# A change to a kernel

A Trainium2 kernel in raw Bass. Each change is traced through the code before it is run; then its result is given, and at the end why.

## The inputs

From the reference program:

~~~python
kernel_name = 'mk_seq_preln_d1_jaxref_r4_e9fa6a'
~~~

The reference program's inputs, by name, type and shape:

~~~text
L0_attn_x: float32 [2, 2048, 256]
L0_attn_Wq: float32 [256, 256]
L0_attn_bq: float32 [256]
L0_attn_Wk: float32 [256, 256]
L0_attn_bk: float32 [256]
L0_attn_Wv: float32 [256, 256]
L0_attn_bv: float32 [256]
L0_attn_Wo: float32 [256, 256]
L0_attn_bo: float32 [256]
L0_ffn_rW1: float32 [256, 512]
L0_ffn_rb1: float32 [512]
L0_ffn_rW2: float32 [512, 4]
L0_ffn_rb2: float32 [4]
L0_ffn_We1: float32 [4, 256, 1024]
L0_ffn_be1: float32 [4, 1024]
L0_ffn_We2: float32 [4, 1024, 256]
L0_ffn_be2: float32 [4, 256]
~~~

## The kernel

This version passes the check below. Parts that the changes do not touch are left out, as marked.

~~~python
# ... lines 1 to 4 stand in the diff
from concourse import mybir
F32 = mybir.dt.float32
F32R = mybir.dt.float32r
BF16 = mybir.dt.bfloat16
ALU = mybir.AluOpType
ACT = mybir.ActivationFunctionType
AXIS = mybir.AxisListType
I32 = mybir.dt.int32
U32 = mybir.dt.uint32
P = 128
BATCH, SEQ, DIM = 2, 2048, 256
HEADS = 16
HD = DIM // HEADS
TOKENS = BATCH * SEQ
TILES = TOKENS // P
BT = 4
BLOCK = BT * P
BLOCKS = TOKENS // BLOCK
BPS = SEQ // BLOCK
ST = SEQ // P
KD = DIM // P
NHEADS = BATCH * HEADS
EXPERTS, HIDDEN, RHID = 4, 1024, 512
MH = HIDDEN // P
MR = RHID // P
JUMP, LOCAL_STRENGTH, WINDOW, EPS = 0.6, 0.4, 3, 1e-10
# ... lines 31 to 45 left out
PER_TOKEN = 2
# ... lines 47 to 68 left out
def load_stack(sp, dram, which, rows, stack, n, split, signal):
    for h in range(ROW_TILES):
        toks = slice(h * SPLIT, (h + 1) * SPLIT) if split else slice(0, SEQ)
        for j, c in enumerate(rows):
# ... lines 73 to 81 left out
def project(nc, ctx, dram, keep):
    def sb(name, shape, dt=F32):
        return ctx.enter_context(nc.sbuf_tensor(name, shape, dt))
    def sem(name):
        return ctx.enter_context(nc.semaphore(name))
    x_sb, v_sb, ident, max_q, max_k = (keep[n] for n in ("x", "v", "ident", "max_q0", "max_k0"))
    w = {"q": sb("w_q", [P, KD, DIM]), "k": sb("w_k", [P, KD, DIM]), "v": keep["w_v"]}
    bias_v, xnT = keep["bias_v"], keep["xnT"]
# ... lines 90 to 97 left out
    psum = ctx.enter_context(nc.psum_tensor("psum_project", [P, 8, BLOCK], F32))
# ... lines 99 to 108 left out
    pairs = BLOCKS // 2
# ... lines 110 to 114 left out
    block = ctx.enter_context(nc.Block())
    @block.sync
    def _(sp):
# ... lines 118 to 127 left out
        for dst, src in ((bias_qk[:, 0, :], dram["bq"]), (bias_qk[:, 1, :], dram["bk"]),
                         (bias_v[:], dram["bv"].rearrange("(o f) -> o f", o=1).partition_broadcast(P)),
                         (keep["jump"][:], dram["jump"])):
# ... lines 131 to 152 left out
    @block.gpsimd
    def _(pool):
# ... lines 155 to 158 left out
        with pool.Fori(0, pairs) as i:
            for u in range(2):
                pool.wait_ge(var_ready, 2 * i + u + 1)
                nc.gpsimd.tensor_tensor(rstd[u][:], var[u][:], half[:], ALU.pow).then_inc(rstd_ready, 1)
    @block.vector
    def _(dve):
# ... lines 165 to 177 left out
        def normalise(i, u):
# ... lines 179 to 182 left out
            for t in range(BT):
                last = nc.vector.tensor_scalar(xn[u][:, t, :], x_sb[:, ds(n * BT + t, 1), :].squeeze(1),
                                               mv[u][:, t, 0:1], rstd[u][:, t:t + 1], ALU.subtract, ALU.mult)
            last.then_inc(xn_ready, 1)
        def split_qk(n, u, meanwhile):
            for j in range(QK):
# ... lines 189 to 192 left out
                nc.vector.scalar_tensor_tensor(piece[:, 1, :], ps_qk[j], bias_qk[:, j // KD, j % KD:j % KD + 1],
                                               piece[:, 0, :].bitcast(F32), ALU.add, ALU.subtract
# ... lines 195 to 208 left out
    @block.scalar
# ... lines 210 to 227 left out
    @block.tensor
# ... lines 229 to 258 left out
def attend(nc, ctx, dram, keep):
    def sb(name, shape, dt=F32):
        return ctx.enter_context(nc.sbuf_tensor(name, shape, dt))
    def sem(name):
        return ctx.enter_context(nc.semaphore(name))
    x_sb, v_sb, o_sb, ident = (keep[n] for n in ("x", "v", "o", "ident"))
    max_q = [keep["max_q0"], sb("max_q1", [STACK_ROWS, SEQ], F32R)]
    max_k = [keep["max_k0"], sb("max_k1", [STACK_ROWS, SPLIT], F32R)]
    score_q = [sb(f"score_q{u}", [STACK_ROWS, SPLIT], F32R) for u in range(2)]
    score_k = [sb(f"score_k{u}", [STACK_ROWS, SEQ], F32R) for u in range(2)]
    w_o, w_r1_hi, w_r1_lo, w_r2, b_r1 = (keep[n] for n in ("w_o", "w_r1_hi", "w_r1_lo", "w_r2", "b_r1"))
    w_v, bias_v, xnT = keep["w_v"], keep["bias_v"], keep["xnT"]
# ... lines 271 to 283 left out
    psum = ctx.enter_context(nc.psum_tensor("psum_attend", [P, 8, BLOCK], F32))
# ... lines 285 to 296 left out
    w_stored, pads_in = keep["w_stored"], keep["pads_in"]
# ... lines 298 to 315 left out
    BANKS = VB * BLOCKS
# ... lines 317 to 323 left out
    block = ctx.enter_context(nc.Block())
    @block.sync
# ... lines 326 to 369 left out
    @block.gpsimd
    def _(pool):
# ... lines 372 to 381 left out
        def stage(n, u):
            nc.gpsimd.tensor_copy(v_ones[u][:, :, 0:HD], v_sb[:, ds(n, 1), 1:ST + 1, :].squeeze(1)
                                  ).then_inc(v_in, 1)
        def add_bias(b):
            for vb in range(VB):
                pool.wait_ge(v_copied, VB * b + vb + 1)
                nc.gpsimd.tensor_tensor(v_tiles(b, vb), v_tiles(b, vb),
                                        bias_v[:].rearrange("p (o h d) -> p o h d", o=1, d=HD)
                                        .broadcast_to([P, 2, HEADS, HD]), ALU.add).then_inc(v_biased, 1)
# ... lines 391 to 393 left out
        stage(0, 0)
        pool.wait_ge(v_in, 1)
        stage(1, 1)
        with pool.Fori(BPS, BLOCKS) as b:
            add_bias(b)
        pool.wait_ge(v_biased, VB * BLOCKS)
# ... lines 400 to 402 left out
        nc.gpsimd.tensor_tensor(w_r1_lo[:], w_r1[:], w_r1_hi[:].bitcast(F32), ALU.subtract).then_inc(route_split, 1)
        pool.wait_ge(route_split, 2)
        nc.gpsimd.tensor_tensor(x_sb[:], x_sb[:], bias_o[:].unsqueeze(1).broadcast_to([P, TILES, DIM]),
                                ALU.add).then_inc(route_split, 1)
        pool.wait_ge(route_split, 3)
        def split_chunk(n):
# ... lines 409 to 412 left out
            nc.gpsimd.tensor_tensor(w_pair[:, 1, :], w_raw[:], w_pair[:, 0, :].bitcast(F32), ALU.subtract
                                    ).then_inc(w_lo, 1)
        pool.sem_inc(w_stored, 16)
        for n in range(NHEADS):
            split_chunk(n)
            if n + 2 < NHEADS:
                pool.wait_ge(pv_done, ST * (n + 1) + PV_OPEN)
                pool.wait_ge(v_in, n + 2)
                stage(n + 2, n % 2)
    @block.vector
    def _(dve):
        def maxima(g, t):
            for p in range(2):
                dve.wait_ge(m_ready, 2 * g + p + 1)
                nc.vector.tensor_reduce(part_max[:, t, p:p + 1], ps_m[p].rearrange("q b f -> q (b f)"),
                                        axis=AXIS.X, op=ALU.max).then_inc(m_read, 1)
        def split_shift(m):
            dve.wait_ge(m_read, 2 * ST * (m + 1))
            nc.vector.tensor_reduce(neg_max[:], part_max[:], axis=AXIS.X, op=ALU.max, negate=True
# ... lines 432 to 437 left out
            nc.vector.tensor_tensor(shift[:, 1, :], neg_max[:], shift[:, 0, :].bitcast(F32), ALU.subtract
                                    ).then_inc(shift_ready, 1)
        def normalise(n):
# ... lines 441 to 446 left out
            nc.vector.tensor_tensor(out, tok[:, :, :, 0:HD], inv.unsqueeze(3).broadcast_to([P, BT, BPS, HD]),
                                    ALU.mult).then_inc(tok_used, 1)
# ... lines 449 to 466 left out
    @block.scalar
    def _(act):
        act.sem_inc(pv_done, PV_OPEN)
        act.sem_inc(tok_used, 1)
        def exp(n, kb, c):
# ... lines 472 to 475 left out
            nc.scalar.activation(probs[kb % 2][:, chunk * BLOCK:(chunk + 1) * BLOCK], ps_s[j % 3], ACT.Exp,
# ... lines 477 to 516 left out
    @block.tensor
    def _(pe):
# ... lines 519 to 596 left out
                        pe.wait_ge(score_in[1 - u], 16 * STACK_DMAS * (i + 1 + u))
                        pe.wait_ge(shift_in[1 - u], 16 * SHIFT_DMAS * (i + 1 + u))
                    if more_scores:
                        scores(*nxt, 0)
                    if more_maxima:
                        maxima(g, ahead % ST, mu, 0)
                    if more_scores:
                        scores(*nxt, 1)
                        scores(*nxt, 2)
                    transposes = kb == 0 or (kb == SHIFT_AT and not (last and u))
                    if transposes:
                        pe.wait_ge(m_read, 2 * g if more_maxima else 2 * ST * NHEADS)
                        if kb == 0:
                            transpose_heads(n)
                        else:
                            transpose_shift(n + 1)
                    values(n, kb, u)
                    if more_scores:
                        scores(*nxt, 3)
                    if more_maxima:
                        if kb == 0:
                            pe.wait_ge(tok_copied, n + 1)
                        if kb == SHIFT_AT:
                            pe.wait_ge(shift_copied, n + 2)
                        maxima(g, ahead % ST, mu, 1)
# ... lines 622 to 628 stand in the diff
        return ctx.enter_context(nc.semaphore(name))
    x_sb, v_sb, o_sb, ident, jump = (keep[n] for n in ("x", "v", "o", "ident", "jump"))
    w_o, w_r1_hi, w_r1_lo, w_r2, b_r1 = (keep[n] for n in ("w_o", "w_r1_hi", "w_r1_lo", "w_r2", "b_r1"))
    chosen, table = keep["chosen"], keep["table"]
# ... lines 633 to 639 stand in the diff
    attnT = sb("attnT", [P, KD, BLOCK])
    stats = sb("stats_route", [P, BT, 6])
    mv = sb("mv_route", [P, BT, 2])
    var = sb("var_route", [P, BT])
    rstd = sb("rstd_route", [P, BT])
    xrow = [sb(f"xrow{u}", [P, BT, ROW]) for u in range(XROWS)]
    xT_hi, xT_lo = (sb(n, [P, KD, BLOCK], F32R) for n in ("route_xT_hi", "route_xT_lo"))
    rh = sb("rh", [P, MR, BLOCK])
    logitsT = sb("logitsT", [P, BLOCK])
    b_r2 = sb("b_r2", [P, EXPERTS])
    before = sb("before", [P, 2, EXPERTS, EXPERTS])
    numbers = sb("numbers", [P, 2 * EXPERTS + STEPS + 2 * MOE_TILES])
    ids = sb("ids", [P, TILES])
    counting = sb("counting", [P, 2, P])
    cuts = np.cumsum([0, EXPERTS, STEPS, MOE_TILES, EXPERTS, MOE_TILES])
# ... lines 655 to 660 stand in the diff
    rank = sb("rank", [P, BT, EXPERTS])
    mask = sb("mask", [P, BT, EXPERTS])
    pick = sb("pick", [P, PER_TOKEN, BT, EXPERTS])
    place = sb("place", [P, BT, EXPERTS])
    free_slot = sb("free_slot", [P, EXPERTS])
    picked = sb("picked", [P, PER_TOKEN, BT, EXPERTS])
    slot = sb("slot", [P, PER_TOKEN, BT])
    slot_at = [sb(f"slot_at{u}", [P, PER_TOKEN * BT], U32) for u in range(2)]
    count = sb("count", [P, EXPERTS])
    over = sb("over", [P, EXPERTS, STEPS])
    tiles_of = sb("tiles_of", [P, EXPERTS])
    earlier = sb("earlier", [P, EXPERTS, EXPERTS])
    first_tile = sb("first_tile", [P, EXPERTS])
    reached = sb("reached", [P, MOE_TILES, EXPERTS + 1])
    shift_of = sb("shift_of", [P, EXPERTS])
    by_expert = sb("by_expert", [P, MOE_TILES, EXPERTS])
    start_of = sb("start_of", [P, MOE_TILES])
    expert_of = sb("expert_of", [P, MOE_TILES])
    psum = ctx.enter_context(nc.psum_tensor("psum_route", [P, 8, BLOCK], F32))
    ps_a = [psum[:, 0, :], psum[:, 1, :]]
    ps_w = psum[:, 2:4, :]
    ps_t = psum[:, 4:6, :]
    ps_r = [psum[:, 6, :], psum[:, 7, :]]
    CELLS = BT * EXPERTS
    ps_place, ps_total = ps_a[0][:, 0:CELLS], ps_a[0][:, CELLS:CELLS + EXPERTS]
    half_set, consts_in = sem("half_set"), sem("route_consts_in")
    band_in, staged = sem("band_in"), sem("staged")
    a_ready = [sem(f"a_ready{m}") for m in range(KD)]
    a_copied = [sem(f"a_copied{m}") for m in range(KD)]
    o_ready, residual = sem("o_ready"), sem("residual")
    stat_step, var_ready, rstd_ready = sem("stat_step"), sem("route_var"), sem("route_rstd")
    xn_ready, t_ready, hi_ready, lo_ready = (sem(n) for n in ("route_xn", "route_t", "hi_ready", "lo_ready"))
    r_ready = [sem(f"r_ready{m}") for m in range(MR)]
    rh_ready = [sem(f"rh_ready{m}") for m in range(MR)]
    lg_ready, lg_copied, lg_tr, lg_read = (sem(n) for n in ("lg_ready", "lg_copied", "lg_tr", "lg_read"))
    gate_step, shifted, exp_ready, mask_ready = (sem(n) for n in ("gate_step", "shifted", "exp_ready", "mask_ready"))
# ... lines 697 to 705 stand in the diff
            return dram[name].rearrange(pattern, o=1).partition_broadcast(P)
        def load_band(i):
            if i > 0:
                sp.wait_ge(a_ready[KD - 1], i)
            sp.dma_start(band[:], dram["band"][i % BPS]).then_inc(band_in, 16)
        def store_residual(i):
            sp.wait_ge(residual, i + 1)
            sp.dma_start(dram["out"].rearrange("(n p) f -> p n f", p=P)[:, i * BT:(i + 1) * BT, :],
                         x_sb[:, i * BT:(i + 1) * BT, :]).then_inc(residual_out, 16)
        load_band(0)
        for dst, src in ((b_r2[:], all_partitions("rb2", "(o e) -> o e")),
                         (before[:], all_partitions("before", "(o c) e j -> o c e j")),
                         (numbers[:], all_partitions("numbers", "(o n) -> o n")),
                         (ids[:], dram["ids"]), (counting[:], dram["counting"])):
            sp.dma_start(dst, src).then_inc(consts_in, 16)
        for i in range(1, BLOCKS):
            load_band(i)
            store_residual(i - 1)
        sp.wait_ge(staged, BLOCKS)
        sp.dma_start(keep["w"][0][:].bitcast(F32), dram["w_split"][0:W_CHUNKS].rearrange("c p s f -> p c s f")
                     ).then_inc(first_weights, 16)
        store_residual(BLOCKS - 1)
# ... lines 728 to 743 stand in the diff
            pool.wait_ge(slot_ready, i + 1)
            for c in range(PER_TOKEN):
                for t in range(BT):
                    at = slot_at[i % 2][:, c * BT + t:c * BT + t + 1]
                    nc.gpsimd.indirect_dma_start(dram["xs"], bass.IndirectOffsetOnAxis(ap=at, axis=0),
                                                 xrow[i % XROWS][:, t, :], None).then_inc(scattered[i % 2], 16)
        invert(0)
# ... lines 751 to 763 stand in the diff
            heads, kt = (i // BPS) * HEADS, (i % BPS) * BT
            if i > 0:
                act.wait_ge(a_ready[KD - 1], i)
            def tiles(src, at, n):
                return src[:, heads:heads + HEADS, at:at + n, :].rearrange("p h t d -> p t h d")
            def to(dst):
                return dst[:].rearrange("p t (h d) -> p t h d", d=HD)
            nc.scalar.activation(to(o_st), tiles(o_sb[:, 1:NHEADS + 1], kt, BT), ACT.Copy)
            nc.scalar.activation(to(v_st), tiles(v_sb, kt + 1, BT), ACT.Copy)
            for p0, p1, at in ((0, 64, kt + BT + 1), (64, 96, kt + BT + 1), (96, P, kt)):
                last = nc.scalar.activation(v_halo[p0:p1, :].rearrange("p (h d) -> p h d", d=HD),
                                            v_sb[p0:p1, heads:heads + HEADS, at, :], ACT.Copy)
            last.then_inc(staged, 1)
        def copy_heads(i):
            for m in range(KD):
                act.wait_ge(a_ready[m], i + 1)
                if m == 0 and i > 0:
                    act.wait_ge(o_ready, i)
                nc.scalar.activation(attnT[:, m, :], ps_a[m], ACT.Copy).then_inc(a_copied[m], 1)
# ... lines 783 to 788 stand in the diff
            if i == 1:
                copy_hi(0)
        for i in range(BLOCKS):
            for m in range(MR):
                act.wait_ge(r_ready[m], i + 1)
                nc.scalar.activation(rh[:, m, :], ps_r[m % 2], ACT.Gelu, bias=b_r1[:, m:m + 1]
                                     ).then_inc(rh_ready[m], 1)
            if i + 1 < BLOCKS:
# ... lines 797 to 805 stand in the diff
        per_token = [P, BT, EXPERTS]
        versus = [P, BT, EXPERTS, EXPERTS]
        per_pick = [P, PER_TOKEN, BT, EXPERTS]
        per_tile = [P, MOE_TILES, EXPERTS]
        pairwise = [P, EXPERTS, EXPERTS]
        dve.wait_ge(half_set, SETS)
        dve.wait_ge(consts_in, 16 * CONSTS)
        def small(instruction):
            instruction.then_inc(gate_step, 1)
            done[0] += 1
            dve.wait_ge(gate_step, done[0])
        def read_logits(i):
            dve.wait_ge(lg_tr, i + 1)
            nc.vector.tensor_reduce(logits[:], ps_r[1].rearrange("p (c j e) -> p c e j", c=BT, j=MR)[:, :, 0:EXPERTS, :],
                                    axis=AXIS.X, op=ALU.add).then_inc(lg_read, 1)
        def gate(i):
# ... lines 822 to 844 stand in the diff
            dve.wait_ge(place_ready, i + 1)
            before_block = (regions if i == 0 else free_slot[:])
            small(nc.vector.tensor_tensor(place[:], ps_place.rearrange("p (t e) -> p t e", t=BT),
                                          before_block.unsqueeze(1).broadcast_to(per_token), ALU.add))
            nc.vector.tensor_tensor(free_slot[:], ps_total, before_block, ALU.add).then_inc(place_read, 1)
            dve.wait_ge(place_read, i + 1)
            small(nc.vector.tensor_tensor(picked[:], pick[:], place[:].unsqueeze(1).broadcast_to(per_pick), ALU.mult))
            small(nc.vector.tensor_reduce(slot[:], picked[:], axis=AXIS.X, op=ALU.add))
            if i >= 2:
                dve.wait_ge(scattered[i % 2], 16 * SCATTERS * (i // 2))
            nc.vector.tensor_copy(slot_at[i % 2][:], slot[:].rearrange("p c t -> p (c t)")).then_inc(slot_ready, 1)
        def tabulate():
            small(nc.vector.tensor_tensor(count[:], free_slot[:], regions, ALU.subtract))
            small(nc.vector.tensor_tensor(over[:], count[:].unsqueeze(2).broadcast_to([P, EXPERTS, STEPS]),
                                          full_tiles.unsqueeze(1).broadcast_to([P, EXPERTS, STEPS]), ALU.is_gt))
            small(nc.vector.tensor_reduce(tiles_of[:], over[:], axis=AXIS.X, op=ALU.add))
            small(nc.vector.tensor_scalar_add(tiles_of[:], tiles_of[:], 1.0))
            small(nc.vector.tensor_tensor(earlier[:], before[:, 1], tiles_of[:].unsqueeze(1).broadcast_to(pairwise),
                                          ALU.mult))
            small(nc.vector.tensor_reduce(first_tile[:], earlier[:], axis=AXIS.X, op=ALU.add))
            small(nc.vector.memset(reached[:], 0.0))
            small(nc.vector.tensor_tensor(reached[:, :, 0:EXPERTS], tile_at.unsqueeze(2).broadcast_to(per_tile),
                                          first_tile[:].unsqueeze(1).broadcast_to(per_tile), ALU.is_ge))
            small(nc.vector.tensor_tensor(chosen[:], reached[:, :, 0:EXPERTS], reached[:, :, 1:EXPERTS + 1],
                                          ALU.subtract))
            small(nc.vector.scalar_tensor_tensor(shift_of[:], first_tile[:], -float(SLOTS), regions, ALU.mult, ALU.add))
            small(nc.vector.tensor_tensor(by_expert[:], chosen[:], shift_of[:].unsqueeze(1).broadcast_to(per_tile),
                                          ALU.mult))
            small(nc.vector.tensor_reduce(start_of[:], by_expert[:], axis=AXIS.X, op=ALU.add))
            small(nc.vector.tensor_tensor(start_of[:], start_of[:], tile_slots, ALU.add))
            small(nc.vector.tensor_scalar_min(start_of[:], start_of[:], float(EXPERTS * REGION)))
            small(nc.vector.tensor_copy(table[:, 0, :], start_of[:]))
            small(nc.vector.tensor_tensor(by_expert[:], chosen[:], expert_at.unsqueeze(1).broadcast_to(per_tile),
                                          ALU.mult))
            small(nc.vector.tensor_reduce(expert_of[:], by_expert[:], axis=AXIS.X, op=ALU.add))
            nc.vector.tensor_copy(table[:, 1, :], expert_of[:]).then_inc(table_ready, 1)
        def normalise(i):
            tiles = slice(i * BT, (i + 1) * BT)
            row = xrow[i % XROWS]
            dve.wait_ge(o_ready, i + 1)
            nc.vector.tensor_tensor(x_sb[:, tiles, :].rearrange("p t f -> p (t f)"),
                                    ps_w.rearrange("p b f -> p (b f)"),
                                    x_sb[:, tiles, :].rearrange("p t f -> p (t f)"), ALU.add).then_inc(residual, 1)
# ... lines 888 to 891 left out
            dve.wait_ge(stat_step, 2 * i + 1)
            for t in range(BT):
                last = nc.vector.bn_aggr(mv[:, t, :], stats[:, t, :])
            last.then_inc(stat_step, 1)
            dve.wait_ge(stat_step, 2 * i + 2)
            nc.vector.tensor_scalar_add(var[:], mv[:, :, 1], LN_EPS).then_inc(var_ready, 1)
            if i >= 2:
                read_logits(i - 2)
            if i >= XROWS:
                dve.wait_ge(scattered[i % 2], 16 * SCATTERS * (i // 2 - 1))
            nc.vector.tensor_copy(row[:, :, ID_AT], ids[:, tiles])
            dve.wait_ge(rstd_ready, i + 1)
            for t in range(BT):
                last = nc.vector.tensor_scalar(row[:, t, 0:DIM], x_sb[:, i * BT + t, :],
                                               mv[:, t, 0:1], rstd[:, t:t + 1], ALU.subtract, ALU.mult)
            last.then_inc(xn_ready, 1)
        normalise(0)
        for i in range(BLOCKS):
            dve.wait_ge(hi_ready, i + 1)
            nc.vector.tensor_tensor(xT_lo[:], ps_t, xT_hi[:].bitcast(F32), ALU.subtract).then_inc(lo_ready, 1)
            if i >= 2:
                give_slots(i - 2)
            if i + 1 < BLOCKS:
                normalise(i + 1)
            else:
# ... lines 917 to 925 stand in the diff
    def _(pe):
        def heads(i):
            pe.wait_ge(band_in, 16 * (i + 1))
            pe.wait_ge(staged, i + 1)
            if i >= 4:
                pe.wait_ge(place_read, i - 3)
            for m in range(KD):
                if i > 0:
                    pe.wait_ge(a_copied[m], i)
                feats = slice(m * P, (m + 1) * P)
                for t in range(BT):
                    nc.tensor.matmul(ps_a[m][:, t * P:(t + 1) * P], o_st[:, t, feats], jump[:],
                                     start=t == 0, stop=False)
                for t in range(BT):
                    q0, q1 = max(0, t * P - WINDOW), min(BLOCK, (t + 1) * P + WINDOW)
                    c0 = t * WIN + q0 - (t * P - WINDOW)
                    nc.tensor.matmul(ps_a[m][:, q0:q1], v_st[:, t, feats], band[:, c0:c0 + q1 - q0],
                                     start=False, stop=False)
                for q0, c0 in ((0, BT * WIN), (BLOCK - WINDOW, BT * WIN + WINDOW)):
                    last = nc.tensor.matmul(ps_a[m][:, q0:q0 + WINDOW], v_halo[:, feats], band[:, c0:c0 + WINDOW],
                                            start=False, stop=q0 > 0)
                last.then_inc(a_ready[m], 1)
        def projection(i):
            for m in range(KD):
                pe.wait_ge(a_copied[m], i + 1)
# ... lines 951 to 958 left out
        def transposes(i):
# ... lines 960 to 962 left out
            for k in range(KD):
                for t in range(BT):
                    last = nc.tensor.transpose(ps_t[:, k, t * P:(t + 1) * P],
                                               xrow[i % XROWS][:, t, k * P:(k + 1) * P], ident[:])
            last.then_inc(t_ready, 1)
        def router(i):
            pe.wait_ge(lo_ready, i + 1)
            for m in range(MR):
# ... lines 971 to 979 left out
                for n, (w, xs, k) in enumerate(terms):
# ... lines 981 to 995 left out
        def count_slots(i):
            pe.wait_ge(mask_ready, i + 1)
            pe.wait_ge(a_copied[0], min(i + 4, BLOCKS))
            if i > 0:
                pe.wait_ge(place_read, i)
            cells = mask[:].rearrange("p t e -> p (t e)")
            nc.tensor.matmul(ps_place, counting[:, 0, :], cells, start=True, stop=False)
            for t in range(1, BT):
                nc.tensor.matmul(ps_place[:, t * EXPERTS:], counting[:, 1, :], cells[:, 0:(BT - t) * EXPERTS],
                                 start=False, stop=False)
            for t in range(BT):
                last = nc.tensor.matmul(ps_total, counting[:, 1, :], cells[:, t * EXPERTS:(t + 1) * EXPERTS],
                                        start=False, stop=t == BT - 1)
            last.then_inc(place_ready, 1)
        heads(0)
        projection(0)
        heads(1)
        for i in range(BLOCKS):
            transposes(i)
            if i >= 1:
                router_logits(i - 1)
            if i >= 2:
                count_slots(i - 2)
            if i + 1 < BLOCKS:
                projection(i + 1)
            if i >= 1:
                transpose_logits(i - 1)
            if i + 2 < BLOCKS:
                heads(i + 2)
            router(i)
        count_slots(BLOCKS - 2)
# ... lines 1027 to 1033 stand in the diff
        return ctx.enter_context(nc.semaphore(name))
    LAG, PS_H, H, HALVES = 2, 2, 2, 4
    TURN = 4
    ident, w, chosen, table = (keep[n] for n in ("ident", "w", "chosen", "table"))
    xs = [sb(f"xs{u}", [P, BT, ROW]) for u in range(2)]
    biases = [sb(f"biases{u}", [P, MH + DIM]) for u in range(2)]
    xT = [(sb(f"xT_hi{u}", [P, KD, SLOTS], F32R), sb(f"xT_lo{u}", [P, KD, SLOTS], F32R)) for u in range(2)]
    h = [sb(f"h{c}", [P, SLOTS]) for c in range(H)]
    h_hi = [sb(f"h_hi{c}", [P, SLOTS], F32R) for c in range(HALVES)]
    h_lo = [sb(f"h_lo{c}", [P, SLOTS], F32R) for c in range(HALVES)]
    gates = [sb(f"gates{u}", [P, BT, EXPERTS]) for u in range(2)]
    gate = [sb(f"gate{u}", [P, BT]) for u in range(2)]
    token = [sb(f"token{u}", [P, BT], U32) for u in range(2)]
    rows = [sb(f"rows{u}", [P, BT, DIM]) for u in range(2)]
    y = [sb(f"y{u}", [P, BT, DIM]) for u in range(2)]
    psum = ctx.enter_context(nc.psum_tensor("psum_experts", [P, 8, BLOCK], F32))
    ps_h = [psum[:, c, :] for c in range(PS_H)]
    ps_x = psum[:, 2:4, :]
    ps_y = [psum[:, 4 + 2 * u:6 + 2 * u, :] for u in range(2)]
    scattered, residual_out, first_weights, table_ready = (
        keep[n] for n in ("scattered", "residual_out", "first_weights", "table_ready"))
    xs_in = [sem(f"xs_in{u}") for u in range(2)]
    biases_in = [sem(f"biases_in{u}") for u in range(2)]
    w1_in = [sem(f"w1_in{u}") for u in range(2)]
    w2_in = [sem(f"w2_in{u}") for u in range(2)]
    x_tr, x_hi, x_lo = sem("x_tr"), sem("x_hi"), sem("x_lo")
    prepared, prep_step = sem("prepared"), sem("prep_step")
    h_ready, gelu_done, hi_ready, lo_ready, h_used = (
        sem(n) for n in ("h_ready", "gelu_done", "h_hi_ready", "h_lo_ready", "h_used"))
    y_read, y_gated, y_summed = (sem(n) for n in ("y_read", "y_gated", "y_summed"))
# ... lines 1064 to 1070 stand in the diff
            sp.wait_ge(scattered[u], 16 * SCATTERS)
        for i in range(MOE_TILES):
            u = i % 2
            if i == 0:
                start, expert = 0, 0
            else:
                sp.wait_ge(table_ready, 1)
                start = sp.value_load(table[0:1, 0, i:i + 1], min_val=0, max_val=EXPERTS * REGION)
                expert = sp.value_load(table[0:1, 1, i:i + 1], min_val=0, max_val=EXPERTS - 1)
            if i >= 2:
                sp.wait_ge(x_tr, i - 1)
                sp.wait_ge(prepared, i - 1)
            sp.dma_start(xs[u][:], dram["xs"][ds(start, SLOTS), :].rearrange("(t p) f -> p t f", p=P)
                         ).then_inc(xs_in[u], 16)
            if i >= 1:
                if i >= 2:
                    sp.wait_ge(h_ready, MH * (i - 1))
                sp.dma_start(w[u][:, 0:W1].bitcast(F32),
                             dram["w_split"][ds(expert * W_CHUNKS, W1)].rearrange("c p s f -> p c s f")
                             ).then_inc(w1_in[u], 16)
                if i >= 2:
                    sp.wait_ge(h_used, MH * (i - 1))
                sp.dma_start(w[u][:, W1:].bitcast(F32),
                             dram["w_split"][ds(expert * W_CHUNKS + W1, W_CHUNKS - W1)].rearrange("c p s f -> p c s f")
                             ).then_inc(w2_in[u], 16)
            if i >= 2:
                sp.wait_ge(gelu_done, MH * (i - 1))
                sp.wait_ge(y_read, i - 1)
# ... lines 1099 to 1104 stand in the diff
        pool.wait_ge(residual_out, 16 * BLOCKS)
        for i in range(MOE_TILES):
            u = i % 2
            pool.wait_ge(prepared, i + 1)
            if i >= 1:
                pool.wait_ge(out_stored, 16 * BT * i)
            for t in range(BT):
                nc.gpsimd.indirect_dma_start(rows[u][:, t, :], None, dram["out"],
                                             bass.IndirectOffsetOnAxis(ap=token[u][:, t:t + 1], axis=0),
                                             bounds_check=TOKENS - 1, oob_is_err=False).then_inc(gathered, 16)
            pool.wait_ge(y_summed, i + 1)
            for t in range(BT):
                nc.gpsimd.indirect_dma_start(dram["out"],
                                             bass.IndirectOffsetOnAxis(ap=token[u][:, t:t + 1], axis=0),
                                             y[u][:, t, :], None,
                                             bounds_check=TOKENS - 1, oob_is_err=False).then_inc(out_stored, 16)
        pool.wait_ge(out_stored, 16 * BT * MOE_TILES)
    @block.scalar
    def _(act):
        def split_x(i):
            act.wait_ge(x_tr, i + 1)
            if i >= 2:
                act.wait_ge(h_ready, MH * (i - 1))
            nc.scalar.activation(xT[i % 2][0][:], ps_x, ACT.Copy).then_inc(x_hi, 1)
        split_x(0)
# ... lines 1130 to 1140 left out
    @block.vector
    def _(dve):
        def split_x(i):
            dve.wait_ge(x_hi, i + 1)
            hi, lo = xT[i % 2]
            nc.vector.tensor_tensor(lo[:], ps_x, hi[:].bitcast(F32), ALU.subtract).then_inc(x_lo, 1)
        def prepare(i):
            u = i % 2
            dve.wait_ge(xs_in[u], 16 * (i // 2 + 1))
            nc.vector.tensor_tensor(gates[u][:], xs[u][:, :, GATE_AT:GATE_AT + EXPERTS],
                                    chosen[:, i].unsqueeze(1).broadcast_to([P, BT, EXPERTS]), ALU.mult
# ... lines 1152 to 1155 left out
            nc.vector.tensor_reduce(gate[u][:], gates[u][:], axis=AXIS.X, op=ALU.add).then_inc(prep_step, 1)
            nc.vector.tensor_copy(token[u][:], xs[u][:, :, ID_AT]).then_inc(prepared, 1)
        def halves(i, m):
# ... lines 1159 to 1164 left out
            nc.vector.tensor_tensor(h_lo[m % HALVES][:], h[m % H][:], h_hi[m % HALVES][:].bitcast(F32),
                                    ALU.subtract).then_inc(lo_ready, 1)
        def add_bias(i):
# ... lines 1168 to 1171 left out
            nc.vector.tensor_tensor(y[u][:], ps_y[u].rearrange("p b (t f) -> p (b t) f", f=DIM),
                                    biases[u][:, MH:].unsqueeze(1).broadcast_to([P, BT, DIM]), ALU.add
                                    ).then_inc(y_read, 1)
        def weigh(i):
            u = i % 2
            dve.wait_ge(y_read, i + 1)
            dve.wait_ge(prep_step, 2 * i + 2)
            nc.vector.tensor_tensor(y[u][:], y[u][:], gate[u][:].unsqueeze(2).broadcast_to([P, BT, DIM]), ALU.mult
                                    ).then_inc(y_gated, 1)
        def accumulate(i):
# ... lines 1182 to 1184 left out
            nc.vector.tensor_tensor(y[u][:], y[u][:], rows[u][:], ALU.add).then_inc(y_summed, 1)
        split_x(0)
        prepare(0)
        for i in range(MOE_TILES):
            for m in range(MH):
# ... lines 1190 to 1192 left out
                if i >= 1:
                    if m == 1:
                        add_bias(i - 1)
                    elif m == 2:
                        weigh(i - 1)
# ... lines 1198 to 1202 left out
        weigh(MOE_TILES - 1)
        accumulate(MOE_TILES - 1)
    @block.tensor
    def _(pe):
# ... lines 1207 to 1215 left out
        def hidden(i, m):
# ... lines 1217 to 1228 left out
            for j, (c, xx, k) in enumerate(terms):
# ... lines 1230 to 1232 left out
        def output(i, m):
# ... lines 1234 to 1241 left out
            for t in range(BT):
                toks = slice(t * P, (t + 1) * P)
                for j, (hs, c) in enumerate(((h_hi, 0), (h_hi, 1), (h_lo, 0))):
# ... lines 1245 to 1261 left out
def program(nc, dram):
    with ExitStack() as whole:
        def sb(name, shape, dt=F32):
            return whole.enter_context(nc.sbuf_tensor(name, shape, dt))
        def sem(name):
            return whole.enter_context(nc.semaphore(name))
        keep = {
            "x": sb("x_sb", [P, TILES, DIM]), "ident": sb("ident_sb", [P, P]), "jump": sb("jump_sb", [P, P]),
            "chosen": sb("chosen", [P, MOE_TILES, EXPERTS]), "table": sb("table", [P, 2, MOE_TILES], I32),
            "w_stored": sem("w_stored"), "pads_in": sem("pads_in"), "scattered": [sem(f"scattered{u}") for u in range(2)],
            "residual_out": sem("residual_out"), "first_weights": sem("first_weights"), "table_ready": sem("table_ready"),
        }
        dram["qk_pieces"] = nc.dram_tensor("qk_pieces", (2, NHEADS, HD, PIECES, SEQ), F32, kind="Internal").ap()
        dram["w_split"] = nc.dram_tensor("w_split", (EXPERTS * W_CHUNKS, P, 2, CHUNK), F32, kind="Internal").ap()
        dram["xs"] = nc.dram_tensor("xs", (XS_ROWS, ROW), F32, kind="Internal").ap()
        with ExitStack() as tokens:
            def token_sb(name, shape, dt=F32):
                return tokens.enter_context(nc.sbuf_tensor(name, shape, dt))
            keep["w_o"] = token_sb("w_o", [P, KD, DIM])
            for n in ("w_r1_hi", "w_r1_lo"):
                keep[n] = token_sb(n, [P, KD, RHID], F32R)
            keep["w_r2"] = token_sb("w_r2", [P, MR, QUAD])
            keep["b_r1"] = token_sb("b_r1", [P, MR])
            with ExitStack() as heads:
                def head_sb(name, shape, dt=F32):
                    return heads.enter_context(nc.sbuf_tensor(name, shape, dt))
                keep["v"] = head_sb("v_sb", [P, NHEADS, ST + 2, HD])
                keep["o"] = head_sb("o_sb", [P, NHEADS + 1, ST, HD])
                for n, toks in (("max_q0", SEQ), ("max_k0", SPLIT)):
                    keep[n] = head_sb(n, [STACK_ROWS, toks], F32R)
                keep["w_v"] = head_sb("w_v", [P, KD, DIM])
                keep["bias_v"] = head_sb("bias_v", [P, DIM])
                keep["xnT"] = keep["o"][:, 1:NHEADS + 1].rearrange("p (b k h) t d -> p b k (h t d)", b=BLOCKS, k=KD)
                for stage in (project, attend):
                    with ExitStack() as ctx:
# ... lines 1297 to 1306 stand in the diff
    k = np.where(np.abs(d) <= WINDOW, np.exp(-d ** 2 / np.float32(2.0 * LOCAL_STRENGTH ** 2)), np.float32(0))
    k = k / (k.sum(-1, keepdims=True, dtype=np.float32) + np.float32(EPS))
    k = (np.float32(1.0 - JUMP) * k).astype(np.float32)
    padded = np.zeros((SEQ + 2 * P, SEQ + 2 * P), np.float32)
    padded[P:-P, P:-P] = k
    band = np.zeros((BPS, P, BAND), np.float32)
    for j in range(BPS):
        start = P + j * BLOCK
        for t in range(BT):
            key = start + t * P
            band[j, :, t * WIN:(t + 1) * WIN] = padded[key - WINDOW:key + P + WINDOW, key:key + P].T
        halo = band[j, :, BT * WIN:]
        halo[96:, 0:WINDOW] = padded[start:start + WINDOW, start - P:start].T[96:]
        end = start + BLOCK
        halo[:96, WINDOW:] = padded[end - WINDOW:end, end:end + P].T[:96]
    return band
def kernel(**inputs):
    import concourse.bacc as bacc
    from concourse.bass_utils import run_bass_kernel_spmd
    a = {n.split("_", 2)[2]: np.asarray(v) for n, v in inputs.items() if n.startswith("L0_attn_")}
    f = {n.split("_", 2)[2]: np.asarray(v) for n, v in inputs.items() if n.startswith("L0_ffn_")}
    eye = np.eye(P, dtype=np.float32)
    j, e = np.arange(EXPERTS)[None, :], np.arange(EXPERTS)[:, None]
    pads = np.zeros((SLOTS, ROW), np.float32)
    pads[:, ID_AT] = TOKENS
    we1 = f["We1"].reshape(EXPERTS, KD, P, HIDDEN // CHUNK, CHUNK).transpose(0, 1, 3, 2, 4)
    we2 = f["We2"].reshape(EXPERTS, MH * DIM // CHUNK, CHUNK // DIM, P, DIM).transpose(0, 1, 3, 2, 4)
    we = np.concatenate([we1.reshape(EXPERTS, -1, P, CHUNK), we2.reshape(EXPERTS, -1, P, CHUNK)], axis=1)
# ... lines 1335 to 1344 left out
    arrays = {
# ... lines 1346 to 1351 left out
        "counting": np.stack([p < t, p < P + t], axis=1).astype(np.float32),
        "ident": eye, "jump": np.float32(JUMP) * eye, "band": local_band(),
        "before": np.stack([j > e, j < e]).astype(np.float32),
# ... lines 1355 to 1357 left out
    dram = {n: nc.dram_tensor(f"in_{n}", v.shape, mybir.dt.from_np(v.dtype), kind="ExternalInput").ap()
            for n, v in arrays.items()}
# ... lines 1360 to 1363 left out
~~~

## The check

Each version is built for the chip and then run in the instruction-level simulator with its race detector on. The run must end, and the outputs must be finite and agree with the reference within bounds. A version can fail by a data race, a semaphore race, a deadlock, NaN or inf, wrong values, a read of memory that it has not written, or a refusal by the build. The simulator fills memory that was never written with NaN and refuses most reads of bytes that still belong to an earlier tile.

## Change 1, to the kernel above

~~~diff
--- before.py
+++ after.py
@@ -1,4 +1,3 @@
-import math
 from contextlib import ExitStack
 import numpy as np
 import concourse.bass as bass
@@ -622,7 +621,7 @@
         twice(pe, pairs, body)
         pe.wait_ge(tok_copied, NHEADS)
         transpose_heads(NHEADS)
-def route(nc, ctx, dram, keep):
+def route(nc, ctx, dram, keep, block):
     def sb(name, shape, dt=F32):
         return ctx.enter_context(nc.sbuf_tensor(name, shape, dt))
     def sem(name):
@@ -633,7 +632,6 @@
     XROWS = 4
     band = sb("band", [P, BAND])
     half = sb("half_route", [P, BT])
-    euler = sb("euler", [P, BT, EXPERTS])
     o_st = sb("o_st", [P, BT, DIM])
     v_st = sb("v_st", [P, BT, DIM])
     v_halo = sb("v_halo", [P, DIM])
@@ -655,6 +653,7 @@
     regions, full_tiles, tile_at, expert_at, tile_slots = (numbers[:, int(a):int(b)] for a, b in zip(cuts, cuts[1:]))
     logits = sb("logits", [P, BT, EXPERTS])
     top = sb("top", [P, BT])
+    below_top = sb("below_top", [P, BT, EXPERTS])
     prob = sb("prob", [P, BT, EXPERTS])
     beaten = sb("beaten", [P, BT, EXPERTS, EXPERTS])
     level = sb("level", [P, BT, EXPERTS, EXPERTS])
@@ -697,9 +696,8 @@
     place_ready, place_read, slot_ready = sem("place_ready"), sem("place_read"), sem("slot_ready")
     scattered, residual_out, first_weights, table_ready = (
         keep[n] for n in ("scattered", "residual_out", "first_weights", "table_ready"))
-    CONSTS, SETS = 5, 2 + XROWS
+    CONSTS, SETS = 5, 1 + XROWS
     SCATTERS = PER_TOKEN * BT
-    block = ctx.enter_context(nc.Block())
     @block.sync
     def _(sp):
         def all_partitions(name, pattern):
@@ -728,16 +726,12 @@
     @block.gpsimd
     def _(pool):
         nc.gpsimd.memset(half[:], -0.5).then_inc(half_set, 1)
-        nc.gpsimd.memset(euler[:], math.e).then_inc(half_set, 1)
         for u in range(XROWS):
             nc.gpsimd.memset(xrow[u][:, :, ID_AT:ROW], 0.0).then_inc(half_set, 1)
         pool.wait_ge(half_set, SETS)
         def invert(i):
             pool.wait_ge(var_ready, i + 1)
             nc.gpsimd.tensor_tensor(rstd[:], var[:], half[:], ALU.pow).then_inc(rstd_ready, 1)
-        def exponentials(i):
-            pool.wait_ge(shifted, i + 1)
-            nc.gpsimd.tensor_tensor(prob[:], euler[:], prob[:], ALU.pow).then_inc(exp_ready, 1)
         def scatter(i):
             if i == 0:
                 pool.wait_ge(keep["pads_in"], 16 * (NHEADS + 1))
@@ -751,13 +745,10 @@
         for i in range(BLOCKS):
             if i + 1 < BLOCKS:
                 invert(i + 1)
-            if i >= 1:
-                exponentials(i - 1)
             if i >= 2:
                 scatter(i - 2)
-        scatter(BLOCKS - 2)
-        exponentials(BLOCKS - 1)
-        scatter(BLOCKS - 1)
+        for i in range(BLOCKS - 2, BLOCKS):
+            scatter(i)
     @block.scalar
     def _(act):
         def stage(i):
@@ -783,6 +774,9 @@
         def copy_hi(i):
             act.wait_ge(t_ready, i + 1)
             nc.scalar.activation(xT_hi[:], ps_t, ACT.Copy).then_inc(hi_ready, 1)
+        def exponentials(i):
+            act.wait_ge(shifted, i + 1)
+            nc.scalar.activation(prob[:], below_top[:], ACT.Exp).then_inc(exp_ready, 1)
         for i in range(3):
             stage(i)
             copy_heads(i)
@@ -797,9 +791,12 @@
                 copy_hi(i + 1)
             act.wait_ge(lg_ready, i + 1)
             nc.scalar.activation(logitsT[:], ps_r[0], ACT.Copy).then_inc(lg_copied, 1)
+            if i >= 1:
+                exponentials(i - 1)
             if i + 3 < BLOCKS:
                 stage(i + 3)
                 copy_heads(i + 3)
+        exponentials(BLOCKS - 1)
     @block.vector
     def _(dve):
         done = [0]
@@ -822,23 +819,25 @@
             dve.wait_ge(lg_read, i + 1)
             small(nc.vector.tensor_tensor(logits[:], logits[:], b_r2[:].unsqueeze(1).broadcast_to(per_token), ALU.add))
             small(nc.vector.tensor_reduce(top[:], logits[:], axis=AXIS.X, op=ALU.max))
-            nc.vector.tensor_tensor(prob[:], logits[:], top[:].unsqueeze(2).broadcast_to(per_token), ALU.subtract
+            nc.vector.tensor_tensor(below_top[:], logits[:], top[:].unsqueeze(2).broadcast_to(per_token), ALU.subtract
                                     ).then_inc(shifted, 1)
+            dve.wait_ge(shifted, i + 1)
+            by_j, by_e = below_top[:].unsqueeze(2).broadcast_to(versus), below_top[:].unsqueeze(3).broadcast_to(versus)
+            for c, (scratch, op) in enumerate(((beaten[:], ALU.is_gt), (level[:], ALU.is_ge))):
+                small(nc.vector.tensor_tensor(scratch, by_j, by_e, op))
+                small(nc.vector.tensor_tensor(scratch, scratch, before[:, c].unsqueeze(1).broadcast_to(versus),
+                                              ALU.mult))
+            small(nc.vector.tensor_tensor(beaten[:], beaten[:], level[:], ALU.add))
+            small(nc.vector.tensor_reduce(rank[:], beaten[:], axis=AXIS.X, op=ALU.add))
+            nc.vector.tensor_scalar(mask[:], rank[:], 1.5, None, ALU.is_lt).then_inc(mask_ready, 1)
+            small(nc.vector.tensor_scalar(pick[:, 0], rank[:], 0.5, None, ALU.is_lt))
+            dve.wait_ge(mask_ready, i + 1)
+            small(nc.vector.tensor_tensor(pick[:, 1], mask[:], pick[:, 0], ALU.subtract))
+        def weigh(i):
             dve.wait_ge(exp_ready, i + 1)
             small(nc.vector.tensor_reduce(top[:], prob[:], axis=AXIS.X, op=ALU.add))
             small(nc.vector.reciprocal(top[:], top[:]))
             small(nc.vector.tensor_tensor(prob[:], prob[:], top[:].unsqueeze(2).broadcast_to(per_token), ALU.mult))
-            p_j, p_e = prob[:].unsqueeze(2).broadcast_to(versus), prob[:].unsqueeze(3).broadcast_to(versus)
-            for c, (scratch, op) in enumerate(((beaten[:], ALU.is_gt), (level[:], ALU.is_ge))):
-                small(nc.vector.tensor_tensor(scratch, p_j, p_e, op))
-                small(nc.vector.tensor_tensor(scratch, scratch, before[:, c].unsqueeze(1).broadcast_to(versus),
-                                              ALU.mult))
-            small(nc.vector.tensor_tensor(beaten[:], beaten[:], level[:], ALU.add))
-            small(nc.vector.tensor_reduce(rank[:], beaten[:], axis=AXIS.X, op=ALU.add))
-            small(nc.vector.tensor_scalar(mask[:], rank[:], 1.5, None, ALU.is_lt))
-            nc.vector.tensor_scalar(pick[:, 0], rank[:], 0.5, None, ALU.is_lt).then_inc(mask_ready, 1)
-            dve.wait_ge(mask_ready, i + 1)
-            small(nc.vector.tensor_tensor(pick[:, 1], mask[:], pick[:, 0], ALU.subtract))
             small(nc.vector.tensor_tensor(xrow[i % XROWS][:, :, GATE_AT:GATE_AT + EXPERTS], prob[:], mask[:],
                                           ALU.mult))
         def give_slots(i):
@@ -917,9 +916,11 @@
                 read_logits(i - 1)
             if i >= 1:
                 gate(i - 1)
+                weigh(i - 1)
         give_slots(BLOCKS - 2)
         read_logits(BLOCKS - 1)
         gate(BLOCKS - 1)
+        weigh(BLOCKS - 1)
         give_slots(BLOCKS - 1)
         tabulate()
     @block.tensor
@@ -1027,7 +1028,7 @@
         router_logits(BLOCKS - 1)
         transpose_logits(BLOCKS - 1)
         count_slots(BLOCKS - 1)
-def experts(nc, ctx, dram, keep):
+def experts(nc, ctx, dram, keep, block):
     def sb(name, shape, dt=F32):
         return ctx.enter_context(nc.sbuf_tensor(name, shape, dt))
     def sem(name):
@@ -1064,7 +1065,6 @@
     rows_set, gathered, out_stored = sem("rows_set"), sem("gathered"), sem("out_stored")
     W1 = W_CHUNKS // 2
     SCATTERS = PER_TOKEN * BT * BLOCKS // 2
-    block = ctx.enter_context(nc.Block())
     @block.sync
     def _(sp):
         for u in range(2):
@@ -1099,6 +1099,7 @@
             sp.dma_start(biases[u][:], dram["be"][ds(expert, 1)].squeeze(0)).then_inc(biases_in[u], 16)
     @block.gpsimd
     def _(pool):
+        pool.wait_ge(table_ready, 1)
         for u in range(2):
             nc.gpsimd.memset(rows[u][:], 0.0).then_inc(rows_set, 1)
         pool.wait_ge(rows_set, 2)
@@ -1297,10 +1298,10 @@
                         stage(nc, ctx, dram, keep)
             keep["w"] = [token_sb(f"w{u}", [P, W_CHUNKS, 2, CHUNK], F32R) for u in range(2)]
             token_sb("o_end", [P, NHEADS * (ST + 2) * HD + (NHEADS + 1) * ST * HD - 4 * W_CHUNKS * CHUNK])
-            with ExitStack() as ctx:
-                route(nc, ctx, dram, keep)
-            with ExitStack() as ctx:
-                experts(nc, ctx, dram, keep)
+            with nc.Block() as block:
+                for stage in (route, experts):
+                    with ExitStack() as ctx:
+                        stage(nc, ctx, dram, keep, block)
 def local_band():
     q, t = np.arange(SEQ)[:, None], np.arange(SEQ)[None, :]
     d = (q - t).astype(np.float32)
~~~

### Trace

1. The hunks, in order.
 - `import math` goes.
 - `route` takes `block` and loses `euler` (64 bytes per partition). It gains `below_top` (also 64). `SETS` becomes `1 + XROWS`. Its own `nc.Block()` goes.
 - Pool loses the `euler` memset and `exponentials`. Its tail becomes scatter(6), scatter(7).
 - ACT gains `exponentials(i)`: `below_top` to `prob` with Exp, on `shifted` and `exp_ready`.
 - DVE `gate` ranks on `below_top`. A new `weigh` does the softmax division and the write into `xrow`.
 - `experts` takes `block`, and its Pool stream begins with `pool.wait_ge(table_ready, 1)`.
 - `program` puts both stages in one Block, each still with its own ExitStack.

2. `SETS`. Pool now increments `half_set` once for `half` and four times for the `xrow` memsets, which is 5. `SETS = 1 + 4 = 5`. Pool and DVE both wait for 5, so the count agrees. No printed line still reads `euler` or `math`.

3. Operand legality. `nc.scalar.activation(prob[:], below_top[:], ACT.Exp)` is SBUF to SBUF, fp32, [128,4,4] on both sides, which ScalarE may do. Alternating Gelu and Exp costs table loads; the Trainium skill says the compiler back end places a load before each activation that needs one. The broadcasts of `below_top` have the shapes that the ones of `prob` had.

4. Does anything overwrite `below_top` or `prob` too early? `gate(i)` writes `below_top` with `.then_inc(shifted, 1)`, then waits `shifted >= i+1` before ranking. ACT's exp(i) waits the same value. The next writer is `gate(i+1)`, which follows `weigh(i)` and its `dve.wait_ge(exp_ready, i + 1)`. ACT's exp(i+1) writes `prob` only after `shifted >= i+2`, which follows `weigh(i)`, whose last instruction is a `small` and therefore waited for. `top` is reused by `weigh` after the subtraction that reads it completed through `shifted`. Closed.

5. `mask` and `pick`. `mask` now carries `mask_ready`; `pick[:, 0]` is a `small`. DVE waits `mask_ready >= i+1` before `pick[:, 1]`. PE's `count_slots(i)` needs only `mask`. The next write of `mask`, in `gate(i+1)`, comes after `give_slots(i)`, which waits `place_ready >= i+1`, so the PE reads are over. `slot_ready` for block i follows `weigh(i)`, so the scatter sees finished gate columns.

6. Does the ACT order deadlock? At i=1, ACT waits `lg_ready >= 2`, then `shifted >= 1`.
 - `lg_ready` 2 is PE's `router_logits(1)` in its iteration 2, after `transposes(2)`. That needs `normalise(2)`, which DVE issues in iteration 1 before gate(0).
 - Inside `normalise(2)`, `read_logits(0)` needs PE's `transpose_logits(0)`, whose copy ACT made at i=0.
 - gate(0) then raises `shifted` to 1. weigh(0) stalls DVE until exp(0), which waits for nothing later on DVE.

7. Middle trip, i=4. ACT does the logits copy of 4, exp(3), stage(7), copy_heads(7). exp(3) needs gate(3) in DVE iteration 4. That follows `give_slots(2)` and `normalise(5)`. `count_slots(2)`, in PE iteration 4, needs `a_copied[0] >= 6`, which ACT gave at its i=2. PE's `heads(7)` is in iteration 5 and needs `staged >= 8` and `place_read >= 4`. The first is ACT's stage(7) after exp(3); the second is give_slots(3) in DVE iteration 5, after weigh(3). No cycle.

8. Last trip. At i=7 ACT waits `lg_ready >= 8`. PE reaches `router_logits(7)` after `count_slots(5)` and `count_slots(6)`. The latter needs `mask_ready >= 7` from gate(6), ahead of weigh(6). exp(6) then frees weigh(6), give_slots(6), read_logits(7), gate(7), and the final exp(7) frees weigh(7). Pool's scatter(6) and scatter(7) follow `slot_ready` 7 and 8. The stream ends.

9. Values. Exp of non-positive numbers is finite, the row maximum gives 1, and the sum is at least 1. Ranking `below_top` in place of probabilities keeps the order since exp is monotone; only ties made by rounding could differ. Nothing here moves results past a bound.

10. The merged Block. `experts` takes bytes that `route` gave back. With the Block boundary gone, which early writes hit bytes that route still uses? Taking `ROW` near 264 and packed addresses, route's `logitsT` ends near 51 KB, and `b_r2`, `before`, `numbers` and the tabulate scratch follow. In experts, `xs` and `biases` end near 10.5 KB, `xT` near 27, `h` and its halves near 47.4, the gates and tokens near 47.6, `rows` near 55.8, `y` near 64. So `rows` and `y` lie on the tabulate scratch.

11. `rows`. Its memsets come from Pool, which could otherwise start during `tabulate`. The new `pool.wait_ge(table_ready, 1)` holds them. `table_ready` is on the last DVE instruction of route, and every earlier tabulate step is a `small`. `y` is written by DVE, first in `add_bias(0)` during tile 1, whose input depends on SP's `table_ready` wait. Closed.

12. `xs` and `biases`. SP waits `scattered[u] >= 16 * 32` on both parities before them. All 64 scatters follow give_slots(7), hence `place_ready` 8, hence the earlier PE and ACT work on `band`, `o_st` and `v_st`. ACT's write of `xT` waits `x_tr`, which needs tile 0's transposes.

13. PSUM. `ps_h` on banks 0 and 1 meets `ps_place`, last read under `place_read` in give_slots(7), before the final `slot_ready`. `ps_x` on 2 and 3 was `ps_w`, last read in normalise(7). `ps_y` on 4 to 7 meets `ps_t` and `ps_r`, last read by DVE, or for `ps_r[0]` by ACT, before those scatters. The opening PE waits of experts are left out, but tile 0's data exists only after `xs_in`.

14. DRAM and weights. Pool still waits `residual_out >= 16 * BLOCKS`. `w[1]` lies over old `o`/`v` bytes; SP has already waited `staged >= BLOCKS`, so ACT's reads are over.

15. Semaphores. Route's local ones leave scope while the shared Block is open. Could a number be handed to experts with an old value, or cleared while DVE still waits on `gate_step` in `tabulate`? How numbers are released is not in printed lines, and the Trainium skill does not say. The cross-stage ones (`scattered`, `table_ready`, `residual_out`, `first_weights`) live in `keep`. Two registrations per engine on one Block are equally unseen. Both stay as residual risk, not as a finding.

16. Weighing. No fault follows from printed lines. The riskiest new access is the memset of `rows` over the tabulate scratch, closed by `pool.wait_ge(table_ready, 1)`. A pass is expected; should it fail, a semaphore race from reused numbers is the likeliest form.

Verdict before the run: it passes the check (chance of passing: 66 in 100).

### Result

The version failed with a data race.

~~~text
RaceCondition: Single-core race (core 0)
WRITE(rows1) without proper synchronization with prior op READ(slot_at0) that updates scattered0 to 400, but this WRITE only waited on scattered0 >= 384.
Prior Instruction I-5332 :  PL DMACopy out=[dt.float32@xs_set:[[264, 16896], [1, 264]]] in=[dt.float32@xrow2_set:[[1056, 128], [1, 264]], dt.uint32@slot_at0_set:[[8, 128], [1, 1]], R[Pool_last_index_5330]] queue=qPoolDynamic mode=Copy oob_is_err=True cce_op=AluOpType.bypass single_packet=False ant_dge_precooked=False  update:S[scattered0]+=16
Current Instruction I-7841 :  PL Memset out=[dt.float32@rows1_set:[[1024, 128], [1, 1024]]] mode=Const constant=0  update:S[rows_set]++1
~~~

## Trying a fix

The current WRITE is Pool's memset of `rows1`, and its strongest wait on `scattered0` is 384. The prior READ is a block 6 scatter DMA that uses `slot_at0` and raises the count to 400: three earlier even blocks give 3 * 8 * 16 = 384, plus 16. The new `pool.wait_ge(table_ready, 1)` orders the memset after DVE, whose last wait on that semaphore is `give_slots(6)`, for 16 * 8 * 3 = 384. Pool's queue order does not show that these DMAs have read their offsets. Merging the Blocks removed the boundary; step 11 closed only DVE's accesses. Odd parity has the same gap: `give_slots(7)` waits 384 and `scatter(7)` ends at 512. Pool needs both full counts, 16 * 32, before either memset, as SP already waits.

~~~diff
--- before.py
+++ after.py
@@ -1102,4 +1102,6 @@
         pool.wait_ge(table_ready, 1)
         for u in range(2):
+            pool.wait_ge(scattered[u], 16 * SCATTERS)
+        for u in range(2):
             nc.gpsimd.memset(rows[u][:], 0.0).then_inc(rows_set, 1)
         pool.wait_ge(rows_set, 2)
~~~

Each parity receives 4 blocks * 8 DMAs * 16 = 512, which is `16 * SCATTERS` in `experts`, so both waits end and cover every read of `slot_at0` and `slot_at1`. No later increment follows on either semaphore, and Pool issued all the scatters before waiting, so no deadlock arises. `table_ready` still covers the tabulate scratch. The remaining risk is another overlap in left-out PE or ACT lines, or reused semaphore numbers, which this early stop may have hidden. Chance of passing: 84 in 100.

The patched version passed the check.

The run confirms that waiting for 512 on both parities closes the reported race and that the stream ends; the patched version was not run on a chip. The patch cures the fault and keeps the merged Block. It gives up any overlap of the two `rows` memsets with the last scatters. No single run separated the two waits, so the need for both rests on the code. SP already holds the same waits, and the check found no other fault.

## Why change 1 failed

The rule behind the message is that a writer must be ordered after the reader's completion; here a lower count of the same semaphore, reached through DVE, does not stand for it. The waits in `route` serve buffer reuse, so the last scatters on each parity have no waiter there.

In the kernel before the change each stage opened its own `nc.Block()`; that boundary likely ordered the pair. Whether a chip would be harmed is unclear (not run): the Trainium skill says that consecutive Pool instructions are no barrier between Q7 cores.

The trace in hindsight. Step 11 went wrong: its argument from `table_ready` and the `small` steps covers DVE's accesses only. It took over the false conclusion of step 10, "So `rows` and `y` lie on the tabulate scratch". The range that step 10 gave for `rows`, 47.6 to 55.8 KB, also covers `logitsT` and other buffers declared after it, `slot_at` among them, and a Pool DMA reads that one.

Listing every reader of those buffers would have found `bass.IndirectOffsetOnAxis(ap=at, axis=0)`.

Step 12 used the needed wait, `scattered[u] >= 16 * 32`, but on SP, which protects only SP's loads and what waits for them; Pool's stream had no such wait. It also said that all 64 scatters follow `give_slots(7)`; only block 7's eight must.

Step 16 named this memset as the riskiest access and closed it with the same incomplete line. Its "No fault follows from printed lines." was false: the scatter that reads `slot_at`, its increments and the waits that stop at 384 are all printed. The semaphore reuse in step 15 did not show: the patched version keeps the merged Block and passed.

To carry over. When two stages are merged into one Block, list for each early write every reader of the bytes beneath it, offset reads of indirect DMAs included, and check that the writer's waits, its own or those it inherits through another engine, reach the last completion count of each, not the count an earlier buffer reuse needed.
